# A change to a kernel

A Trainium2 kernel in raw Bass. Each change is traced through the code before it is run; then its result is given, and at the end why.

## The inputs

From the reference program:

~~~python
kernel_name = 'mk_prb_d1_jaxref_r8_0dc7c0'
_drawn_inputs = setup_inputs
def setup_inputs(seed: int=0):
    np.random.seed(seed)
    _w = jnp.asarray
    def _L0_attn_setup():
        import jax, jax.numpy as jnp
        import numpy as np
        HEADS = 16
        DIM_HEAD = 64
        RMS_EPS = 1e-12
        key = jax.random.key(seed)
        k1, k2, k3 = jax.random.split(key, 3)
        b, n, dim = (2, 256, 128)
        dim_inner = HEADS * DIM_HEAD
        x = jax.random.normal(k1, (b, n, dim), dtype=jnp.float32)
        gamma = jnp.ones((dim,), dtype=jnp.float32)
        w_qkv = jax.random.normal(k2, (dim, 3 * dim_inner), dtype=jnp.float32) * dim ** (-0.5)
        w_out = jax.random.normal(k3, (dim_inner, dim), dtype=jnp.float32) * dim_inner ** (-0.5)
        return {'x': x, 'gamma': gamma, 'w_qkv': w_qkv, 'w_out': w_out}
    _L0_attn_in = _L0_attn_setup()
    def _L0_ffn_setup():
        import jax, jax.numpy as jnp
        import numpy as np
        B, S, D, F, E = (2, 256, 128, 512, 8)
        LN_EPS = 1e-05
        def _layer_norm(x, gamma, beta):
            mu = jnp.mean(x, axis=-1, keepdims=True)
            var = jnp.mean(jnp.square(x - mu), axis=-1, keepdims=True)
            return (x - mu) * jax.lax.rsqrt(var + LN_EPS) * gamma + beta
        key = jax.random.key(seed)
        ks = jax.random.split(key, 8)
        def xavier(k, shape):
            fan_in, fan_out = (shape[-1], shape[-2])
            a = jnp.sqrt(6.0 / (fan_in + fan_out))
            return jax.random.uniform(k, shape, jnp.float32, -a, a)
        return {'tgt': jax.random.normal(ks[0], (B, S, D), jnp.float32), 'Wr': xavier(ks[1], (E, D)), 'br': jnp.zeros((E,), jnp.float32), 'W1': xavier(ks[2], (E, F, D)), 'b1': jnp.zeros((E, F), jnp.float32), 'W2': xavier(ks[3], (E, D, F)), 'b2': jnp.zeros((E, D), jnp.float32), 'gamma': jnp.ones((D,), jnp.float32), 'beta': jnp.zeros((D,), jnp.float32)}
    _L0_ffn_in = _L0_ffn_setup()
    _d = {'L0_attn_x': _L0_attn_in['x'], 'L0_attn_gamma': _L0_attn_in['gamma'], 'L0_attn_w_qkv': _L0_attn_in['w_qkv'], 'L0_attn_w_out': _L0_attn_in['w_out'], 'L0_ffn_Wr': _L0_ffn_in['Wr'], 'L0_ffn_br': _L0_ffn_in['br'], 'L0_ffn_W1': _L0_ffn_in['W1'], 'L0_ffn_b1': _L0_ffn_in['b1'], 'L0_ffn_W2': _L0_ffn_in['W2'], 'L0_ffn_b2': _L0_ffn_in['b2'], 'L0_ffn_gamma': _L0_ffn_in['gamma'], 'L0_ffn_beta': _L0_ffn_in['beta']}
    _x0 = _d['L0_attn_x']
    _d['L0_attn_x'] = jax.random.normal(jax.random.fold_in(jax.random.key(seed), 1), (4, 1024, 128), dtype=_x0.dtype)
    del _x0
    return _d
def setup_inputs(seed=0):
    import zlib
    import numpy as np
    out = dict(_drawn_inputs(seed))
    spreads = {'L0_attn_gamma': (1.0, 0.2),
     'L0_ffn_br': (0.0, 0.1),
     'L0_ffn_b1': (0.0, 0.1),
     'L0_ffn_b2': (0.0, 0.1),
     'L0_ffn_gamma': (1.0, 0.2),
     'L0_ffn_beta': (0.0, 0.1)}
    factors = {}
    for name, (base, spread) in spreads.items():
        noise = np.random.default_rng([zlib.crc32(name.encode()), seed]).standard_normal(out[name].shape)
        drawn = base * np.exp(spread * noise) if base else spread * noise
        out[name] = jnp.asarray(drawn.astype(out[name].dtype))
    for name, factor in factors.items():
        out[name] = (out[name] * factor).astype(out[name].dtype)
    return out
~~~

## The kernel

This version passes the check below. Parts that the changes do not touch are left out, as marked.

~~~python
from contextlib import ExitStack
import concourse.bass as bass
from concourse import mybir
ALU = mybir.AluOpType
ACT = mybir.ActivationFunctionType
AX_X = mybir.AxisListType.X
AX_XY = mybir.AxisListType.XY
F32 = mybir.dt.float32
F32R = mybir.dt.float32r
BF16 = mybir.dt.bfloat16
I32 = mybir.dt.int32
U32 = mybir.dt.uint32
P = 128
BANK = 512
LN_EPS = 1e-5
RMS_EPS = 1e-12
TINY = 1e-30
MASKED = -1e30
LOWEST = -3e38
def attention_and_experts(nc, x, attn_gamma, w_qkv, w_out, w_router, b_router,
                          w1, b1, w2, b2, ffn_gamma, ffn_beta, out):
    BATCH, SEQ, D = x.shape
    EXPERTS, FF, _ = w1.shape
    HEAD = 64
    HEADS = w_out.shape[0] // HEAD
    PAIRS = HEADS // 2
    TILES = SEQ // P
    ALL_TILES = BATCH * TILES
    GROUP = BANK // P
    FT = FF // P
    SCALE = float(HEAD) ** -0.5
    assert D == P and SEQ == 2 * BANK and FF == BANK and 2 * HEAD == P
    x_tiles = x.rearrange("b (t p) d -> p (b t) d", p=P)
    out_tiles = out.rearrange("b (t p) d -> p (b t) d", p=P)
    with ExitStack() as whole:
        def sb(ctx, name, shape, dt=F32):
            return ctx.enter_context(nc.sbuf_tensor(name, shape, dt))
        def ps(ctx, name, shape, dt=F32):
            return ctx.enter_context(nc.psum_tensor(name, shape, dt))
        def sem(name):
            return whole.enter_context(nc.semaphore(name))
        acc = sb(whole, "acc", [P, ALL_TILES, D])
# ... lines 43 to 74 left out
        CUT = [0, 12, ALL_TILES]
        REGIONS = len(CUT) - 1
        RT = [CUT[r + 1] - CUT[r] for r in range(REGIONS)]
        MOST = max(RT)
        REGION = [2 * n + EXPERTS - 1 for n in RT]
        FIRST_TILE = [sum(REGION[:r]) for r in range(REGIONS + 1)]
        SORTED = FIRST_TILE[REGIONS]
        ZERO_TILES = 6
        ZERO_CUT = [0, -(-REGION[0] // ZERO_TILES), SORTED // ZERO_TILES]
        assert SORTED % ZERO_TILES == 0
        sorted_x = nc.dram_tensor("sorted_x", [SORTED * P, D], F32).ap()
        sorted_y = nc.dram_tensor("sorted_y", [SORTED * P, D], F32).ap()
# ... lines 87 to 145 left out
        y_added = sem("y_added")
# ... lines 147 to 151 left out
        comb_step = sem("comb_step")
# ... lines 153 to 157 left out
        RESULTS = 3
        RSQRT_STEPS = 11
        def rsqrt_step(dve, n, v, y, t):
            if n == 0:
                return dve.tensor_scalar(t.bitcast(I32), v.bitcast(I32), 1, None, ALU.logical_shift_right)
            if n == 1:
                return dve.tensor_scalar(y.bitcast(I32), t.bitcast(I32), -1.0, float(0x5F3759DF), ALU.mult, ALU.add)
            if (n - 2) % 3 == 0:
                return dve.tensor_tensor(t, y, y, ALU.mult)
            if (n - 2) % 3 == 1:
                return dve.scalar_tensor_tensor(out=t, in0=t, scalar=-0.5, in1=v, op0=ALU.mult, op1=ALU.mult)
            return dve.scalar_tensor_tensor(out=y, in0=t, scalar=1.5, in1=y, op0=ALU.add, op1=ALU.mult)
        def qkv_weights(sp, hp):
            src = w_qkv.rearrange("d (s h c) -> d s h c", s=3, c=P)
            sp.dma_start(w_raw[:], src[:, :, bass.ds(hp, 1)].rearrange("d s h c -> d (s h) c")
                         ).then_inc(qkv_loaded, 16)
        def w_hi(act, hp):
            act.wait_ge(qkv_loaded, hp * 16 + 16)
            act.activation(wqk_hi[:], w_raw[:, 0:2], ACT.Copy).then_inc(wqk_hi_done, 1)
        def w_lo(dve, hp):
            dve.wait_ge(wqk_hi_done, hp + 1)
            dve.tensor_tensor(wqk_lo[:], w_raw[:, 0:2], wqk_hi[:].bitcast(F32),
                              ALU.subtract).then_inc(wqk_split, 1)
        with ExitStack() as ph1:
            LOAD = 3
            LOADS = [(a, min(a + LOAD, FIRST_TILE[r + 1]), r) for r in range(REGIONS)
# ... lines 184 to 188 left out
            def xn_of(t):
                return xn[:, t]
# ... lines 191 to 203 left out
            before = sb(ph1, "before", [P, EXPERTS, EXPERTS])
# ... lines 205 to 249 left out
            turned_rows = [tbank[:, 0:P], tbank[:, P:2 * P]]
            assert 3 * MOST * EXPERTS <= BANK
            per_batch = TILES // GROUP
            GROUPS0 = RT[0] // GROUP
            EARLY = 4
            ALL_GROUPS = ALL_TILES // GROUP
# ... lines 256 to 261 left out
            def tbank_counts(n, r):
                w = MOST * EXPERTS
                return tbank[:, (n + 1) * w:(n + 1) * w + RT[r] * EXPERTS].rearrange("p (t e) -> p t e", e=EXPERTS)
            def freed(u):
                return u // 4 + 1
            BESIDE = {}
            PAIR_AT = 34
            N_TURNED = ALL_GROUPS - EARLY
            def at_step(j, kind, *n):
                BESIDE.setdefault(j, []).append((kind, *n))
# ... lines 272 to 294 left out
            COPIES_AT = PAIR_AT + 16
# ... lines 296 to 300 left out
            SHIFT_AT = PAIR_AT + 34
            def expert_steps(eng, step):
                for j in range(SORTED + 3):
                    step(j, j, None)
            def has(j, i, tile):
                return i is not None or 0 <= j + tile < SORTED
            def expert_of(eng, tile):
                return eng.value_load(tile_expert[0:1, bass.ds(tile, 1)], min_val=0, max_val=EXPERTS - 1)
            def times(k, i, ring):
                return k // ring
            with nc.Block() as block:
                def lay_first_shift(sp):
                    sp.wait_ge(shift_turned, 1)
                    sp.dma_start(q_b0[0][HEAD:HEAD + 1, 0:BANK].bitcast(F32).rearrange("o (t p) -> o t p", p=P),
                                 shift[:, 0].bitcast(F32)).then_inc(shift_done[0], 16)
# ... lines 316 to 322 left out
                    def zero(r):
                        for i in range(ZERO_CUT[r], ZERO_CUT[r + 1]):
                            part = sorted_x[i * ZERO_TILES * P:(i + 1) * ZERO_TILES * P, :]
                            sp.dma_start(part.rearrange("(p a) d -> p (a d)", p=P), zeros[:]
                                         ).then_inc(zeroed[r], 16)
# ... lines 328 to 360 left out
                def _(pool):
# ... lines 362 to 411 left out
                    pool.wait_ge(beta_added, ALL_GROUPS)
                    pool.wait_ge(turned, len(units))
                    pool.wait_ge(nT_lowered, ALL_GROUPS)
                    for s in range(2):
# ... lines 416 to 419 left out
                def _(act):
# ... lines 421 to 428 left out
                    def normed(b):
                        act.wait_ge(xn_ready, (b + 1) * per_batch)
                        act.wait_ge(scale_ready, 1 if (b + 1) * TILES <= CUT[1] else 2)
                        for t in range(TILES):
                            ins = act.activation(nrm_parts[b % 2][:, t], xn_of(b * TILES + t), ACT.Copy,
                                                 scale=nscale[:, b * TILES + t:b * TILES + t + 1])
                        ins.then_inc(nrm_ready, 1)
# ... lines 436 to 457 left out
                    def exponentials(r):
                        act.wait_ge(exp_asked, r + 1)
                        act.activation(second[r][:], gap[r][:], ACT.Exp).then_inc(exp_done, 1)
                    act.wait_ge(small_loaded, 16 * 4)
                    for u in range(len(units)):
                        if units[u] == ("w1", 0):
                            normed(0)
# ... lines 465 to 520 left out
                    def rows_to_hi(j, k):
                        act.wait_ge(rows_turned, j + 1 + (LOAD + 1))
                        act.activation(rowsT_hi[:, k % 2], turned_rows[k % 2], ACT.Copy).then_inc(rows_hi, 1)
# ... lines 524 to 529 left out
                    def then(ins):
                        steps[0] += 1
                        ins.then_inc(dve_step, 1)
                        dve.wait_ge(dve_step, steps[0])
# ... lines 534 to 537 left out
                    def statistics(r):
                        for t in range(RT[r]):
                            if t == 0 or (CUT[r] + t) % TILES == 0:
                                dve.wait_ge(x_loaded[(CUT[r] + t) // TILES], 16)
                            ins = dve.bn_stats(stats[:, t], acc[:, CUT[r] + t])
                        then(ins)
                        for t in range(RT[r]):
                            ins = dve.bn_aggr(moments[:, t], stats[:, t])
                        then(ins)
# ... lines 547 to 567 left out
                    def lower(e):
                        u = at_unit[("w1", e)]
                        dve.wait_ge(act_read, w1_units.index(u) + 1)
                        dve.tensor_tensor(w1T_lo[:, e], bank[u % 4][:], w1T_hi[:, e].bitcast(F32),
                                          ALU.subtract).then_inc(bank_free[u % 4], 1)
# ... lines 573 to 622 left out
                    def experts_of(r):
                        n = REGION[r]
                        over = [P, n, EXPERTS]
                        dve.wait_ge(set_up, 6)
                        then(dve.tensor_tensor(past[:, 0:n], tile_no[:, 0:n].unsqueeze(2).broadcast_to(over),
                                               ends[r][:].unsqueeze(1).broadcast_to(over), ALU.is_ge))
                        then(dve.tensor_reduce(expert_f[:, 0:n], past[:, 0:n], AX_X, ALU.add))
                        dve.tensor_scalar(tile_expert[:, FIRST_TILE[r]:FIRST_TILE[r + 1]], expert_f[:, 0:n],
                                          float(EXPERTS - 1), None, ALU.min).then_inc((set_up, experts_known)[r], 1)
                    def weights_of(r):
                        toks = slice(CUT[r], CUT[r + 1])
                        dve.wait_ge(exp_done, r + 1)
                        then(dve.tensor_scalar(gap[r][:], second[r][:], 1.0, None, ALU.add))
                        then(dve.reciprocal(weights[:, 0, toks], gap[r][:]))
                        then(dve.tensor_tensor(weights[:, 1, toks], second[r][:], weights[:, 0, toks], ALU.mult))
# ... lines 638 to 655 left out
                    def rows_to_lo(j, k):
                        dve.wait_ge(rows_hi, j + 1)
                        dve.tensor_tensor(rowsT_lo[:, k % 2], turned_rows[k % 2], rowsT_hi[:, k % 2].bitcast(F32),
                                          ALU.subtract).then_inc(rows_split, 1)
# ... lines 660 to 714 left out
                def _(pe):
# ... lines 716 to 747 left out
                    def logits(g):
                        u = at_unit[("xn", g)]
                        r = 1 if g >= GROUPS0 else 0
                        pe.wait_ge(bank_free[u % 4], freed(u))
                        if g == GROUPS0:
                            pe.wait_ge(slots_ready, 1)
                        for q in range(GROUP):
                            ins = pe.matmul(lbank[:, g * GROUP + q - CUT[r]], xnT[:, g % 2, q * P:(q + 1) * P], wrT[:],
                                            start=True, stop=True)
                        ins.then_inc(logits_done, 1)
                    def count(r):
                        pe.wait_ge(chosen_ready, r + 1)
                        pe.matmul(tbank_counts(0, r), earlier[:], chosen[:, 0:RT[r]], start=True, stop=True)
                        pe.matmul(tbank_counts(1, r), ones[:], chosen[:, 0:RT[r]], start=True, stop=True).then_inc(counted, 1)
                    pe.wait_ge(small_loaded, 16 * 4)
                    pe.wait_ge(set_up, 5)
                    for u, (kind, n) in enumerate(units):
# ... lines 765 to 772 left out
                        if kind == "xn" and n in (GROUPS0 - 1, ALL_GROUPS - 1):
                            logits(n)
                    for u in range(len(units) - 4, len(units)):
                        pe.wait_ge(bank_free[u % 4], freed(u))
                    pe.wait_ge(set_up, 7)
# ... lines 778 to 780 left out
                    def turn_rows(j, k, i):
                        m, n = load_of[j]
                        if n == 0:
                            pe.wait_ge(rows_loaded[m % 2], m // 2 * 16 + 16)
                        pe.transpose(turned_rows[k % 2], rows[:, m % 2, n], ident[:]).then_inc(rows_turned, 1)
# ... lines 786 to 808 left out
                            pe.matmul(bank[k % 2][:], rowsT_hi[:, k % 2], w_hi, start=True, stop=False)
                            pe.matmul(bank[k % 2][:], rowsT_hi[:, k % 2], w_lo, start=False, stop=False)
                            pe.matmul(bank[k % 2][:], rowsT_lo[:, k % 2], w_hi, start=False,
                                      stop=True).then_inc(hidden_done, 1)
                        if has(j, i, -2):
                            pe.wait_ge(relu_done, j - 1)
                            pe.wait_ge(expert_copied, j - 3 + 4)
                            for f in range(FT):
                                ins = pe.matmul(obank[k % 2][:], hiddenT[:, (k - 2) % 2, f],
                                                w2T[:, bass.ds(e_out, 1), f].rearrange("p e d -> p (e d)"),
                                                start=(f == 0), stop=(f == FT - 1))
                            ins.then_inc(expert_out, 1)
                        for kind, *n in BESIDE.get(j, ()):
                            if kind == "turn":
                                g = n[0]
                                pe.wait_ge(nrm_scaled, 2 * (g - EARLY) + 2)
                                if g > EARLY:
                                    pe.wait_ge(spare_copied, g - EARLY)
                                for q in range(GROUP):
                                    ins = pe.transpose(spare[:, q * P:(q + 1) * P],
                                                       nrm_parts[g // 2 % 2][:, (g * GROUP + q) % TILES], ident[:])
                                ins.then_inc(spare_turned, 1)
                            elif kind == "project":
                                unit, w = n[0], n[0] // 2
                                cols = slice(unit % 2 * BANK, (unit % 2 + 1) * BANK)
                                if unit == 0:
                                    pe.wait_ge(nT_lowered, 2)
                                    pe.wait_ge(wqk_split, 1)
                                    pe.wait_ge(spare_copied, N_TURNED)
                                else:
                                    pe.wait_ge(lo_done, unit)
                                pe.matmul(spare[:], wqk_hi[:, w], nT_hi[:, cols], start=True, stop=False)
                                pe.matmul(spare[:], wqk_hi[:, w], nT_lo[:, cols], start=False, stop=False)
                                pe.matmul(spare[:], wqk_lo[:, w], nT_hi[:, cols], start=False,
                                          stop=True).then_inc(spare_turned, 1)
                            elif kind == "values":
                                if n[0] == 0:
                                    pe.wait_ge(lo_done, 4)
                                else:
                                    pe.wait_ge(v_done, 1)
                                for q in range(GROUP):
                                    t0 = (n[0] * GROUP + q) * P
                                    ins = pe.matmul(spare[:, q * P:(q + 1) * P], nT[:, t0:t0 + P], w_raw[:, 2],
                                                    start=True, stop=True)
                                ins.then_inc(spare_turned, 1)
                            elif kind == "max_scores":
                                m = n[0]
                                if m == 0:
                                    pe.wait_ge(v_done, 2)
                                    pe.wait_ge(copies_done, 64)
                                    pe.wait_ge(attn_consts, CONSTS0)
                                else:
                                    pe.wait_ge(max_taken, m)
                                w = (m + 1) * P
                                pe.matmul(spare[:, 0:w], q_a0[0][:, m * P:w], k_a0[0][:, 0:w], start=True, stop=False)
                                pe.matmul(spare[:, w - P:w], later[:], ident16[:], start=False,
                                          stop=True).then_inc(max_scores, 1)
                            elif kind == "shift":
                                pe.wait_ge(max_taken, GROUP)
                                pe.transpose(spare[0:GROUP, 0:P], row_max[:, 0, 0:GROUP],
                                             ident[:]).then_inc(spare_turned, 1)
                    expert_steps(pe, step)
        with ExitStack() as ph2:
            q_a = [q_a0, [sb(ph2, f"q_a1{s}", [P, SEQ], F32R) for s in range(2)]]
            k_a = [k_a0, [sb(ph2, f"k_a1{s}", [P, SEQ], F32R) for s in range(2)]]
            q_b = [[t[0:HEAD + 1, :] for t in q_b0],
                   [sb(ph2, f"q_b1{s}", [HEAD + 1, SEQ], F32R) for s in range(2)]]
            k_b = [[t[0:HEAD + 1, :] for t in k_b0],
                   [sb(ph2, f"k_b1{s}", [HEAD + 1, SEQ], F32R) for s in range(2)]]
            v_hi = [v_hi0, sb(ph2, "v_hi1", [P, TILES, 2, HEAD + 1], F32R)]
            v_lo = [v_lo0, sb(ph2, "v_lo1", [P, TILES, 2, HEAD], F32R)]
            RING = 6
            PROBS = 4
            probs = sb(ph2, "probs", [P, PROBS, BANK])
            p_hi = sb(ph2, "p_hi", [P, RING, BANK], F32R)
            p_lo = sb(ph2, "p_lo", [P, RING, BANK], F32R)
            raw = sb(ph2, "raw", [HEAD + 1, 2, 2, BANK])
            heads = sb(ph2, "heads", [P, SEQ])
            FOLD = 16
            den = sb(ph2, "den", [FOLD, 2, BANK // FOLD])
            inv = sb(ph2, "inv", [FOLD, 2, BANK // FOLD])
            scale = sb(ph2, "scale", [HEAD, 2, BANK])
            inv_rows = nc.dram_tensor("inv_rows", [2, BANK], F32).ap()
            wo = sb(ph2, "wo", [P, D])
            places = sb(ph2, "places", [P, 2 * GROUP], U32)
            two_y = sb(ph2, "two_y", [P, 2 * GROUP, D])
            x_row = sb(ph2, "x_row", [P, GROUP, D])
            gstat = sb(ph2, "gstat", [P, GROUP, 6])
            gmom = sb(ph2, "gmom", [P, GROUP, 2])
            gvar = sb(ph2, "gvar", [P, 3, GROUP])
            max_ps = ps(ph2, "max_ps", [P, 2, BANK])
            score_ps = [ps(ph2, f"score_ps{i}", [P, BANK]) for i in range(2)]
            head_ps = ps(ph2, "head_ps", [P, SEQ])
            misc_ps = [ps(ph2, f"misc_ps{i}", [P, BANK]) for i in range(2)]
            chunks = [(half, j, max(half * BANK, j * P))
                      for half, keys in ((0, (0, 3, 1, 2)), (1, (0, 7, 1, 6, 2, 5, 4, 3))) for j in keys]
            LAST = [3, 11]
            CH = len(chunks)
            DIAG = [q0 == j * P for _, j, q0 in chunks]
            WIDTH = [(half + 1) * BANK - q0 for half, _, q0 in chunks]
            LAG = 4
            CHAIN = [("fold", 5), ("invert", 8), ("store", 9), ("spread", 12), ("normalise", 16)]
            G = BATCH * 2
            ALL_HEADS = PAIRS * G
            ALL_PAIRS = PAIRS * BATCH
            max_parts = [(0, 0), (1, 1), (2, 0), (3, 1), (7, None), (6, None), (5, None), (4, None)]
            MAX_AT = [0, 1, 2, 3, 5, 7, 10, 11]
            FIRST_WIDE = {0: (4, 5), 1: (6,), 2: (7,)}
            FIRST_MAX_AT = [3, 4, 5, 6, 7, 8, 9, 10]
            PARTS = len(max_parts)
            BEFORE = [-1, -1, 0, 1, 3, 4, 5, 6]
            HALF_MAX = [3, PARTS - 1]
            assert CH % 2 == 0
            PROJECT_AT = [{1: 0, 2: 1, 3: 2, 5: 3, 6: 4, 10: 5}, {}]
            GATHER_AT = [(1, c) for c in (6, 7, 8, 9, 10, 11)] + [(2, c) for c in (1, 3, 5)]
            COMBINE = ([("centre", q) for q in range(GROUP)] + [("first", q) for q in range(GROUP)]
                       + [("second", q) for q in range(GROUP)] + [("stats", q) for q in range(GROUP)]
                       + [("moments", 0), ("variance", 0)] + [("rsqrt", n) for n in range(RSQRT_STEPS)]
                       + [("gamma", q) for q in range(GROUP)] + [("sum", q) for q in range(GROUP)])
            COMBINE_STEPS = len(COMBINE)
            COMBINE_AT = [(g, c) for g in (3, 4, 5, 6, 7) for c in (0, 1, 4, 6, 8, 9, 10, 11)][:COMBINE_STEPS]
            Y_AT = {11: 0, 22: 1}
            MISC_KINDS = ("project", "shift", "y")
            TAKEN_LATER = {"project_lo": "project", "add": "y"}
            def beside(at):
                g, c = at // CH, at % CH
                hp, r = g // G, g % G
                order = []
                if g < ALL_HEADS:
                    order.append(("score", g, c))
                if g == 0 and c in FIRST_WIDE:
                    order += [("max", 0, m) for m in FIRST_WIDE[c]]
                values = at >= LAG and (at - LAG) // CH < ALL_HEADS
                if values:
                    order.append(("pv", (at - LAG) // CH, (at - LAG) % CH))
                max_at = MAX_AT if g else FIRST_MAX_AT
                if g + 1 < ALL_HEADS and c in max_at:
                    order.append(("max", g + 1, max_at.index(c)))
                if values:
                    order.append(("pv_low", (at - LAG) // CH, (at - LAG) % CH))
                if c in PROJECT_AT[g % 2] and g // 2 + 1 < ALL_PAIRS:
                    order.append(("project", g // 2 + 1, PROJECT_AT[g % 2][c]))
                    order.append(("project_lo", *order[-1][1:]))
                p, since = (g - 2) // 2, (g % 2) * CH + c
                if 0 <= p < ALL_PAIRS - 1 and since in Y_AT:
                    order.append(("y", p, Y_AT[since]))
                    order.append(("add", p, Y_AT[since]))
                if g + 1 < ALL_HEADS and c == 8:
                    order.append(("shift", g + 1, 0))
                if g < ALL_HEADS and c == (0 if g else 2):
                    order.append(("shift", g, 1))
                for kind, lag in CHAIN:
                    if (at >= lag and (at - lag) // CH < ALL_HEADS and (at - lag) % CH in LAST
                            and at - lag != ALL_HEADS * CH - 1):
                        order.append((kind, (at - lag) // CH, LAST.index((at - lag) % CH)))
                if g < ALL_HEADS and (r, c) in GATHER_AT:
                    order.append(("gather", GATHER_AT.index((r, c)), hp))
                if g < ALL_HEADS and (r, c) in COMBINE_AT:
                    order.append(("combine", COMBINE_AT.index((r, c)), hp))
                if r == G - 3 and c == 10 and hp + 1 < PAIRS:
                    order.append(("weights", 0, hp + 1))
                return order
            def numbered(order):
                out_, place, n = [], {}, 0
                for o in order:
                    if o[0] in MISC_KINDS:
                        place[o] = n
                        out_.append((*o, n))
                        n += 1
                    elif o[0] in TAKEN_LATER:
                        out_.append((*o, place[(TAKEN_LATER[o[0]], *o[1:])]))
                    else:
                        out_.append((*o, None))
                return out_
            order = []
            for at in range(ALL_HEADS * CH + 2 * CH):
                order += beside(at)
            last, pair = ALL_HEADS - 1, ALL_PAIRS - 1
            order += [("y", pair, 0), ("add", pair, 0), ("broadcast", last, 1), ("invert_wide", last, 1),
                      ("normalise", last, 1), ("y", pair, 1), ("add", pair, 1)]
            order = numbered(order)
            misc_units = [o[:3] for o in order if o[0] in MISC_KINDS]
            def n_max(g, m):
                return g * PARTS + m
            def n_chunk(g, c):
                return g * CH + c
            def n_half(g, half):
                return g * 2 + half
            def n_y(p, n):
                return p * 2 + n
            def results_stored(eng):
                for n in range(RESULTS):
                    eng.wait_ge(expert_stored[n], 16 * (1 + len(range(n, SORTED, RESULTS))))
            with nc.Block() as block:
                @block.sync
                def _(sp):
                    def out_weights(hp):
                        sp.dma_start(wo[:], w_out[bass.ds(hp * P, P), :]).then_inc(wout_loaded, 16)
                    def fold_denominator(g, half):
                        sp.wait_ge(raw_out, n_half(g, half) + 1)
                        sp.dma_start(den[:, half], raw[HEAD:HEAD + 1, g % 2, half].rearrange("o (f n) -> o f n", f=FOLD)
                                     ).then_inc(den_folded[half], 16)
                    def store_inverse(g, half):
                        sp.wait_ge(inverted, n_half(g, half) + 1)
                        sp.dma_start(inv_rows[half].rearrange("(f n) -> f n", f=FOLD), inv[:, half]
                                     ).then_inc(inv_stored[half], 16)
                    def spread_inverse(g, half):
                        sp.wait_ge(inv_stored[half], 16 * g + 16)
                        sp.dma_start(scale[:, half], inv_rows[half].partition_broadcast(HEAD)
                                     ).then_inc(scale_spread[half], 16)
                    def copies(p):
                        i = p % 2
                        sp.wait_ge(hi_done, p * 8 + 8)
                        for s in range(2):
                            k_hi, q_hi = k_a[i][s][0:HEAD, :].bitcast(F32), q_a[i][s][0:HEAD, :].bitcast(F32)
                            sp.dma_start(k_a[i][s][HEAD:P, :].bitcast(F32), k_hi).then_inc(copies_done, 16)
                            sp.dma_start(q_b[i][s][0:HEAD, :].bitcast(F32), q_hi).then_inc(copies_done, 16)
                    out_weights(0)
                    def lay_shift(g, half):
                        sp.wait_ge(shift_turned, n_half(g, half) + 1)
                        row = q_b[g // 2 % 2][g % 2][HEAD:HEAD + 1, half * BANK:(half + 1) * BANK]
                        sp.dma_start(row.bitcast(F32).rearrange("o (t p) -> o t p", p=P),
                                     shift[:, half].bitcast(F32)).then_inc(shift_done[half], 16)
                    for kind, g, c, u in order:
                        if kind == "shift":
                            lay_shift(g, c)
                        elif kind == "project" and c == 3:
                            copies(g)
                        elif kind == "project" and c == 5 and g % BATCH == BATCH - 1 and g + 1 < ALL_PAIRS:
                            sp.wait_ge(misc_ready, u + 1)
                            qkv_weights(sp, g // BATCH + 1)
                        elif kind == "gather" and g == 0:
                            sp.wait_ge(group_taken, c + 1)
                            if c == 0:
                                results_stored(sp)
                            sp.dma_start(x_row[:], x_tiles[:, c * GROUP:(c + 1) * GROUP]).then_inc(x_again, 16)
                        elif kind == "fold":
                            fold_denominator(g, c)
                        elif kind == "store":
                            store_inverse(g, c)
                        elif kind == "spread":
                            spread_inverse(g, c)
                        elif kind == "y" and c == 1 and g % BATCH == BATCH - 1 and g + 1 < ALL_PAIRS:
                            sp.wait_ge(misc_ready, u + 1)
                            out_weights(g // BATCH + 1)
                    sp.wait_ge(comb_step, PAIRS * COMBINE_STEPS)
                    for p in range(BATCH):
                        for n in range(2):
# ... lines 1057 to 1071 left out
                            if c == 0 and n == 0:
                                results_stored(pool)
                            pool.sem_inc(waited, 1)
                            pool.indirect_dma_start(
                                two_y[:, n], None, sorted_y,
                                bass.IndirectOffsetOnAxis(ap=places[:, n:n + 1], axis=0)).then_inc(gathered, 16)
                        if kind == "score":
                            slot = n_chunk(g, c) % RING
                            pool.wait_ge(probs_ready, n_chunk(g, c) + 1 + 2)
                            w = WIDTH[c]
                            pool.tensor_tensor(p_lo[:, slot, 0:w], probs[:, n_chunk(g, c) % PROBS, 0:w],
                                               p_hi[:, slot, 0:w].bitcast(F32),
                                               ALU.subtract).then_inc(p_split, 1)
                @block.scalar
                def _(act):
                    act.sem_inc(probs_ready, 2)
                    def project(p, n, u):
                        i = p % 2
                        act.wait_ge(misc_ready, u + 1)
                        src = misc_ps[u % 2]
                        if n < 4:
                            dst, cols = (q_a, k_a)[n // 2][i], slice(n % 2 * BANK, (n % 2 + 1) * BANK)
                            for s in range(2):
                                act.activation(dst[s][0:HEAD, cols], src[s * HEAD:(s + 1) * HEAD, :],
                                               ACT.Copy).then_inc(hi_done, 1)
                        else:
                            t = (n - 4) * GROUP
                            act.activation(v_hi[i][:, t:t + GROUP, :, 0:HEAD],
                                           src[:].rearrange("p (t s c) -> p t s c", s=2, c=HEAD),
                                           ACT.Copy).then_inc(v_hi_done, 1)
                    def shifts(g, half, u):
                        act.wait_ge(misc_ready, u + 1)
                        act.activation(shift[:, half], misc_ps[u % 2][0:GROUP, 0:P], ACT.Copy,
                                       scale=-1.0).then_inc(shift_turned, 1)
                    for kind, g, c, u in order:
                        if kind == "score":
                            width = WIDTH[c]
                            act.wait_ge(scores_ready, n_chunk(g, c) + 1)
                            act.wait_ge(pv_done, n_chunk(g, c) + 1)
                            if n_chunk(g, c) >= PROBS:
                                act.wait_ge(p_split, n_chunk(g, c) - PROBS + 1)
                            for p, ring in ((probs, PROBS), (p_hi, RING)):
                                ins = act.activation(p[:, n_chunk(g, c) % ring, 0:width],
                                                     score_ps[n_chunk(g, c) % 2][:, 0:width], ACT.Exp,
                                                     scale=SCALE)
                            ins.then_inc(probs_ready, 1)
                        elif kind == "project":
                            project(g, c, u)
                        elif kind == "weights":
                            w_hi(act, c)
                        elif kind == "shift":
                            shifts(g, c, u)
                        elif kind == "pv_low" and c in LAST:
                            half = LAST.index(c)
                            cols = slice(half * BANK, (half + 1) * BANK)
                            act.wait_ge(pv_done, n_chunk(g, c) + 1 + RING)
                            if g >= 2:
                                act.wait_ge(normalised, n_half(g - 2, half) + 1)
                            act.activation(raw[:, g % 2, half], head_ps[0:HEAD + 1, cols],
                                           ACT.Copy).then_inc(raw_out, 1)
                @block.vector
                def _(dve):
                    def project(p, n, u):
                        i = p % 2
                        if n >= 4:
                            t = (n - 4) * GROUP
                            dve.wait_ge(v_hi_done, p * 2 + (n - 3))
                            dve.tensor_tensor(v_lo[i][:, t:t + GROUP],
                                              misc_ps[u % 2][:].rearrange("p (t s c) -> p t s c", s=2, c=HEAD),
                                              v_hi[i][:, t:t + GROUP, :, 0:HEAD].bitcast(F32),
                                              ALU.subtract).then_inc(v_done, 1)
                            return
                        cols = slice(n % 2 * BANK, (n % 2 + 1) * BANK)
                        src = misc_ps[u % 2]
                        for s in range(2):
                            dve.wait_ge(hi_done, p * 8 + (n * 2 + s + 1))
                            hi = (q_a, k_a)[n // 2][i][s][0:HEAD, cols].bitcast(F32)
                            lo = q_a[i][s][HEAD:P, cols] if n < 2 else k_b[i][s][0:HEAD, cols]
                            ins = dve.tensor_tensor(lo, src[s * HEAD:(s + 1) * HEAD, :], hi, ALU.subtract)
                        ins.then_inc(lo_done, 1)
                    def maximum(g, m):
                        t, bank = max_parts[m]
                        dve.wait_ge(max_scores, n_max(g, m) + 1)
                        if bank is None:
                            src, axes = max_ps[:, :, 0:(t + 1) * P // 2], AX_XY
                        else:
                            src, axes = max_ps[:, bank, 0:(t + 1) * P], AX_X
                        dve.tensor_reduce(row_max[:, g % 2, t:t + 1], src, axes, ALU.max).then_inc(max_taken, 1)
                    summed = [0]
                    added = [0]
                    def combine(hp, part):
                        step, q = COMBINE[part]
                        tile, one = hp * GROUP + q % GROUP, x_row[:, q % GROUP]
                        if part == 0:
                            dve.wait_ge(small2_loaded, 32)
                            dve.wait_ge(x_again, hp * 16 + 16)
                        dve.wait_ge(comb_step, hp * COMBINE_STEPS + part)
                        if step == "centre":
                            ins = dve.tensor_scalar(one, one, mean[:, tile:tile + 1], rstd[:, tile:tile + 1],
                                                    ALU.subtract, ALU.mult)
                        elif step in ("first", "second"):
                            n = 1 if step == "second" else 0
                            if n == 0 and q == 0:
                                dve.wait_ge(gathered, hp * (16 * 2 * GROUP) + 16 * 2 * GROUP)
                            ins = dve.scalar_tensor_tensor(out=one, in0=two_y[:, n * GROUP + q],
                                                           scalar=weights[:, n, tile:tile + 1], in1=one,
                                                           op0=ALU.mult, op1=ALU.add)
                        elif step == "stats":
                            ins = dve.bn_stats(gstat[:, q], one)
                        elif step == "moments":
                            for q in range(GROUP):
                                ins = dve.bn_aggr(gmom[:, q], gstat[:, q])
                        elif step == "variance":
                            ins = dve.tensor_scalar(gvar[:, 0], gmom[:, :, 1], LN_EPS, None, ALU.add)
                        elif step == "rsqrt":
                            ins = rsqrt_step(dve, q, gvar[:, 0], gvar[:, 1], gvar[:, 2])
                        elif step == "gamma":
                            ins = dve.scalar_tensor_tensor(out=one, in0=one, scalar=gmom[:, q, 0:1], in1=fgamma[:],
                                                           op0=ALU.subtract, op1=ALU.mult)
                        else:
                            if q == 0 and added[0]:
                                dve.wait_ge(y_added, added[0] + 2)
                            ins = dve.scalar_tensor_tensor(out=acc[:, tile], in0=one, scalar=gvar[:, 1, q:q + 1],
                                                           in1=acc[:, tile], op0=ALU.mult, op1=ALU.add)
                            summed[0] = hp * COMBINE_STEPS + part + 1
                        ins.then_inc(comb_step, 1)
                    def invert(g, half):
                        dve.wait_ge(den_folded[half], 16 * g + 16)
                        dve.reciprocal(inv[:, half], den[:, half]).then_inc(inverted, 1)
                    def normalise(g, half):
                        cols = slice(half * BANK, (half + 1) * BANK)
                        s = g % 2
                        if g == ALL_HEADS - 1 and half:
                            dve.wait_ge(wide_inverted, 1)
                        else:
                            dve.wait_ge(scale_spread[half], 16 * g + 16)
                        dve.tensor_tensor(heads[s * HEAD:(s + 1) * HEAD, cols], raw[0:HEAD, s, half], scale[:, half],
                                          ALU.mult).then_inc(normalised, 1)
                    def add_y(p, n, u):
                        tile0 = p % BATCH * TILES + n * GROUP
                        toks = slice(tile0, tile0 + GROUP)
                        dve.wait_ge(misc_ready, u + 1)
                        if summed[0]:
                            dve.wait_ge(comb_step, summed[0])
                        dve.tensor_tensor(acc[:, toks], misc_ps[u % 2][:].rearrange("p (t d) -> p t d", t=GROUP),
                                          acc[:, toks], ALU.add).then_inc(y_added, 1)
                        added[0] += 1
                    dve.sem_inc(pv_done, RING)
                    dve.sem_inc(y_added, 2)
                    for kind, g, c, u in order:
                        if kind == "max":
                            maximum(g, c)
                        elif kind == "project_lo":
                            project(g, c, u)
                        elif kind == "weights":
                            w_lo(dve, c)
                        elif kind == "invert":
                            invert(g, c)
                        elif kind == "invert_wide":
                            dve.wait_ge(den_broadcast, 1)
                            dve.reciprocal(scale[:, c], max_ps[0:HEAD, c]).then_inc(wide_inverted, 1)
                        elif kind == "normalise":
                            normalise(g, c)
                        elif kind == "add":
                            add_y(g, c, u)
                        elif kind == "gather" and g == 0:
                            dve.tensor_copy(places[:].rearrange("p (n q) -> p n q", n=2),
                                            slots[:, :, c * GROUP:(c + 1) * GROUP]).then_inc(group_taken, 1)
                        elif kind == "combine":
                            combine(c, g)
                @block.tensor
                def _(pe):
                    def misc_read(kind, g, n):
                        if kind == "project" and n < 4:
                            pe.wait_ge(lo_done, g * 4 + (n + 1))
                        elif kind == "project":
                            pe.wait_ge(v_done, g * 2 + (n - 3))
                        elif kind == "shift":
                            pe.wait_ge(shift_turned, n_half(g, n) + 1)
                        else:
                            pe.wait_ge(y_added, n_y(g, n) + 3)
                    def misc_bank(u):
                        if u >= 2:
                            misc_read(*misc_units[u - 2])
                        return misc_ps[u % 2]
                    def project(p, n, u):
                        toks = (p % BATCH) * SEQ
                        dst = misc_bank(u)
                        if n < 4:
                            w = n // 2
                            cols = slice(toks + n % 2 * BANK, toks + (n % 2 + 1) * BANK)
                            if n == 0 and p % BATCH == 0:
                                pe.wait_ge(wqk_split, p // BATCH + 1)
                            pe.matmul(dst[:], wqk_hi[:, w], nT_hi[:, cols], start=True, stop=False)
                            pe.matmul(dst[:], wqk_hi[:, w], nT_lo[:, cols], start=False, stop=False)
                            ins = pe.matmul(dst[:], wqk_lo[:, w], nT_hi[:, cols], start=False, stop=True)
                        else:
                            for q in range(GROUP):
                                t0 = toks + ((n - 4) * GROUP + q) * P
                                ins = pe.matmul(dst[:, q * P:(q + 1) * P], nT[:, t0:t0 + P], w_raw[:, 2],
                                                start=True, stop=True)
                        ins.then_inc(misc_ready, 1)
                    def max_scores_of(g, m):
                        i, s = g // 2 % 2, g % 2
                        t, bank = max_parts[m]
                        if m == 0 and s == 0:
                            pe.wait_ge(copies_done, g // 2 * 64 + 64)
                            pe.wait_ge(lo_done, g // 2 * 4 + 4)
                        if g or BEFORE[m] >= 0:
                            pe.wait_ge(max_taken, n_max(g, BEFORE[m]) + 1)
                        rows = q_a[i][s][:, t * P:(t + 1) * P]
                        for b in (0, 1) if bank is None else (bank,):
                            w = (t + 1) * P // 2 if bank is None else (t + 1) * P
                            k0 = b * w if bank is None else 0
                            last = bank is not None or b == 1
                            ins = pe.matmul(max_ps[:, b, 0:w], rows, k_a[i][s][:, k0:k0 + w],
                                            start=True, stop=not last)
                            if last:
                                ins = pe.matmul(max_ps[:, b, w - P:w], later[:], ident16[:], start=False, stop=True)
                        ins.then_inc(max_scores, 1)
                    def shifts(g, half, u):
                        dst = misc_bank(u)
                        pe.wait_ge(max_taken, n_max(g, HALF_MAX[half]) + 1)
                        pe.transpose(dst[0:GROUP, 0:P], row_max[:, g % 2, half * GROUP:(half + 1) * GROUP],
                                     ident[:]).then_inc(misc_ready, 1)
                    def score(g, c):
                        half, j, q0 = chunks[c]
                        i, s = g // 2 % 2, g % 2
                        dst = score_ps[(g * CH + c) % 2][:, 0:(half + 1) * BANK - q0]
                        keys, qs = slice(j * P, (j + 1) * P), slice(q0, (half + 1) * BANK)
                        pe.wait_ge(probs_ready, n_chunk(g, c) + 1)
                        if g == 2 and c == 0:
                            pe.wait_ge(attn_consts, CONSTS)
                        if j == 0:
                            pe.wait_ge(shift_done[half], 16 * g + 16)
                        pe.matmul(dst, k_a[i][s][:, keys], q_a[i][s][:, qs], start=True, stop=False)
                        ins = pe.matmul(dst, k_b[i][s][:, keys], q_b[i][s][:, qs], start=False, stop=not DIAG[c])
                        if DIAG[c]:
                            ins = pe.matmul(dst[:, 0:P], ident16[:], later[:], start=False, stop=True)
                        ins.then_inc(scores_ready, 1)
                    def values(g, c):
# ... lines 1313 to 1325 left out
                    def low_values(g, c):
                        half, j, q0 = chunks[c]
                        i, s = g // 2 % 2, g % 2
                        width = (half + 1) * BANK - q0
                        slot, cols = (g * CH + c) % RING, slice(q0, (half + 1) * BANK)
                        pe.wait_ge(p_split, n_chunk(g, c) + 1)
                        pe.matmul(head_ps[0:HEAD + 1, cols], v_hi[i][:, j, s], p_lo[:, slot, 0:width],
                                  start=False, stop=c in LAST).then_inc(pv_done, 1)
                    def project_out(p, n, u):
                        dst = misc_bank(u)
                        pe.wait_ge(normalised, n_half(2 * p + 1, n) + 1)
                        if p % BATCH == 0 and n == 0:
                            pe.wait_ge(wout_loaded, p // BATCH * 16 + 16)
                        for t in range(GROUP):
                            q0 = (n * GROUP + t) * P
                            ins = pe.matmul(dst[:, t * D:(t + 1) * D], heads[:, q0:q0 + P], wo[:],
                                            start=True, stop=True)
                        ins.then_inc(misc_ready, 1)
# ... lines 1344 to 1362 left out
_INS = ['L0_attn_x', 'L0_attn_gamma', 'L0_attn_w_qkv', 'L0_attn_w_out', 'L0_ffn_Wr', 'L0_ffn_br', 'L0_ffn_W1',
        'L0_ffn_b1', 'L0_ffn_W2', 'L0_ffn_b2', 'L0_ffn_gamma', 'L0_ffn_beta']
_OUTS = [((4, 1024, 128), 'float32')]
def kernel(**inputs):
# ... lines 1367 to 1372 left out
    for name in _INS:
        a = _np.ascontiguousarray(inputs[name])
        arrays[f"in_{name}_dram"] = a
        args.append(nc.dram_tensor(f"in_{name}_dram", a.shape, _mybir.dt.from_np(a.dtype), kind="ExternalInput").ap())
    for i, (shape, dtype) in enumerate(_OUTS):
        dt = _mybir.dt.from_np(_np.dtype(dtype))
        args.append(nc.dram_tensor(f"out_{i}_dram", shape, dt, kind="ExternalOutput").ap())
    attention_and_experts(nc, *args)
    r = _run(nc, [arrays], core_ids=[0])
    got = tuple(r.results[0][f"out_{i}_dram"] for i in range(len(_OUTS)))
    return got[0]
~~~

## The check

Each version is built for the chip and then run in the instruction-level simulator with its race detector on. The run must end, and the outputs must be finite and agree with the reference within bounds. A version can fail by a data race, a semaphore race, a deadlock, NaN or inf, wrong values, a read of memory that it has not written, or a refusal by the build. The simulator fills memory that was never written with NaN and refuses most reads of bytes that still belong to an earlier tile. The race detector takes semaphore waits and drains, with what follows from them, as order. Queue order serves between TensorE's matmuls and transposes, except in the row-tile case below; on another engine it does not order a compute instruction's write after an earlier compute instruction's read, whatever the distance. It also counts as data races, when nothing orders them, two engines on one PSUM bank and 32-partition quadrant, reads included; two matmuls from different row tiles of one tiling mode into one bank and quadrant; and two Pool instructions in which different Q7 cores both read or both write the same 16 partitions, the cores being counted from each operand's start partition. A wait on an engine's compute instruction covers its earlier compute instructions. Most reads of SBUF or PSUM bytes last written under another tensor's name are refused, padding included.

## Change 1, to the kernel above

~~~diff
--- before.py
+++ after.py
@@ -926,7 +926,10 @@
                        + [("moments", 0), ("variance", 0)] + [("rsqrt", n) for n in range(RSQRT_STEPS)]
                        + [("gamma", q) for q in range(GROUP)] + [("sum", q) for q in range(GROUP)])
             COMBINE_STEPS = len(COMBINE)
-            COMBINE_AT = [(g, c) for g in (3, 4, 5, 6, 7) for c in (0, 1, 4, 6, 8, 9, 10, 11)][:COMBINE_STEPS]
+            COMBINE_IN = {2: (6, 8, 11), 3: (0, 1, 2, 5, 6, 7, 8, 11), 4: (0, 4, 5, 6, 7, 10),
+                          5: (1, 4, 5, 6, 7, 8, 9, 11), 6: (0, 4, 5, 11), 7: (0, 1, 2, 4, 6, 8, 9, 11)}
+            COMBINE_AT = [(r, c) for r in sorted(COMBINE_IN) for c in COMBINE_IN[r]]
+            assert len(COMBINE_AT) == COMBINE_STEPS
             Y_AT = {11: 0, 22: 1}
             MISC_KINDS = ("project", "shift", "y")
             TAKEN_LATER = {"project_lo": "project", "add": "y"}
~~~

### Trace

1. The diff has one hunk. It replaces the regular `COMBINE_AT` list with one built from `COMBINE_IN` and asserts its length. The `(r, c)` slots at which `beside` emits `("combine", part, hp)` change. Touched through them: DVE order, `x_row`, `two_y`, `gstat`, `gmom`, `gvar`, `acc`, `comb_step`, and its position relative to `y_added`. No buffer, PSUM bank or shape changes.

2. Does the assert hold? GROUP = 512/128 = 4, so COMBINE has 4+4+4+4 for centre, first, second, stats, then 2, then 11 rsqrt, then 4+4: 37. COMBINE_IN holds 3+8+6+8+4+8 = 37. The assert holds and `index` gives parts 0 to 36 in rising time order, matching `dve.wait_ge(comb_step, hp * COMBINE_STEPS + part)`.

3. The new slots: centre at (2,6),(2,8),(2,11),(3,0); first at (3,1),(3,2),(3,5),(3,6); second at (3,7),(3,8),(3,11),(4,0); stats at (4,4) to (4,7); moments (4,10); variance (5,1); rsqrt from (5,4) to (6,11); gamma (7,0),(7,1),(7,2),(7,4); sum (7,6),(7,8),(7,9),(7,11). The old sums (parts 33 to 36) stood at (7,1),(7,4),(7,6),(7,8).

4. Can the earlier centre or first read early or hang? Gather entry 0 is at (1,6), the last at (2,5), all before (2,6). Centre waits `x_again, hp * 16 + 16`, and first waits `gathered` for all eight gathers. SP issues the x load after `group_taken`, which DVE raised at (1,6). Neither waits on a later DVE item in the printed lines; the Pool lines before its gather are partly left out. For the next hp, `group_taken` follows the previous hp's last sum on DVE, and a wait on it covers earlier DVE instructions, so reuse of `x_row` and `two_y` closes.

5. Are the statistics chained? Each part waits for all previous parts by `comb_step`, so `gstat`, `gmom` and `gvar` are ordered across parts at any spacing. That closes.

6. Now `acc`, which `sum` and `add_y` both update. `Y_AT = {11: 0, 22: 1}` with `since = (g % 2) * CH + c` puts adds at c = 11 of even g and c = 10 of odd g. In r = 7 an add falls at (7,10). Formerly all four sums preceded it; now sum q = 3 at (7,11) follows it. The guard is `if q == 0 and added[0]: dve.wait_ge(y_added, added[0] + 2)`, so only q = 0, at (7,6), waits, and that covers adds up to (6,11).

7. Do the tiles meet? At g = 8hp+7, p = (g-2)//2 = 4hp+2, so p % BATCH = 2 and n = 1: tile0 = 2*8 + 4 = 20, tiles 20 to 23. Sum q = 3 touches tile 4hp+3. For hp = 0 that is 3, disjoint; for hp = 7 it is 31, disjoint; for hp = 5 it is 23, an overlap. There g = 47 and p = 22, below 31, so the add is emitted.

8. Does a later wait close it? Sum 3 waits `comb_step` 5*37+36 = 221, which sum q = 2 raised at (7,9), ahead of the add. The add waits `comb_step, summed[0]`, also 221, which orders sum 2 before add, not add before sum 3.

9. Could another DVE wait between them imply `y_added`? At (7,11) DVE runs max part 7 and invert half 0. Max waits `max_scores`; PE's matmul for it waits `max_taken` of part 6, which DVE ran at (7,10) before the add, since "max" is appended ahead of "y". Invert waits `den_folded[0]`, from the fold at (7,8) fed by `raw_out` at (7,7). PE waits on `y_added` only in `misc_read`, two misc units later; PROJECT_AT[1] is empty and the next misc unit is the shift at (8,0). Nothing covers the add.

10. Is DVE queue order enough? The Trainium skill, on VectorE, says the DRAIN does not make a same-engine read-after-write safe. The add reads and writes `acc[:, 20:24]`; sum 3 reads and writes `acc[:, 23]`. The write after the add's read is also unordered by the check's rule.

11. The count, the `comb_step` chain and the gathers hold. The forecast is a data race on `acc` tile 23 at hp = 5, present on every schedule because no semaphore path exists. No deadlock or build refusal shows ahead of it.

Verdict before the run: it fails with a data race (chance of passing: 4 in 100).

### Result

The version failed with a data race.

~~~text
RaceCondition: Single-core race (core 0)
READ(acc) without proper synchronization with prior op WRITE(acc) which is DVE instruction #1590, but this READ is only synchronized with DVE instructions through #1589.
Prior Instruction I-20816 : DVE TensorTensor wait:S[comb_step]>=221 out=[dt.float32@acc_set+2560:[[4096, 128], [1, 512]]] in=[dt.float32@misc_ps1_set:[[512, 128], [1, 512]], dt.float32@acc_set+2560:[[4096, 128], [1, 512]]] op=AluOpType.add  update:S[y_added]++1
Current Instruction I-20822 : DVE TensorScalarPtr wait:S[comb_step]>=221 out=[dt.float32@acc_set+2944:[[4096, 128], [1, 128]]] in=[dt.float32@x_row_set+384:[[512, 128], [1, 128]], dt.float32@gvar_set+7:[[12, 128], [1, 1]], dt.float32@acc_set+2944:[[4096, 128], [1, 128]]] op0=AluOpType.mult reverse0=False op1=AluOpType.add reverse1=False apply_transpose=False is_tensor_scalar_addr=False is_scalar_tensor_tensor=True is_tensor_tensor_scan=False negate_second_output=False  update:S[comb_step]++1
~~~

## Trying a fix

Steps 6 to 8 found this. The prior TensorTensor is the add at (7,10) with hp = 5, writing `acc` offset 2560, tiles 20 to 23; the current instruction is sum q = 3 on 2944, tile 23. Both wait for `comb_step` 221. A repair must make every sum wait for the adds before it.

~~~diff
--- before.py
+++ after.py
@@ -1193,5 +1193,5 @@
                                                            op0=ALU.subtract, op1=ALU.mult)
                         else:
-                            if q == 0 and added[0]:
+                            if added[0]:
                                 dve.wait_ge(y_added, added[0] + 2)
                             ins = dve.scalar_tensor_tensor(out=acc[:, tile], in0=one, scalar=gvar[:, 1, q:q + 1],
~~~

Each sum now waits for `y_added` to reach the adds already traced on DVE plus the initial 2, so sum q = 3 at (7,11) follows the add's write. All counted increments come from earlier DVE instructions, so no cycle arises, and later adds increment only after the wait. The add's own `comb_step` wait orders the opposite direction. The remaining risk is a fault elsewhere in the moved schedule, which the chain and the gather waits make unlikely. Chance of passing: 94 in 100.

The patched version passed the check.

The run confirms the order that the patched guard supplies; the patched version was not run on a chip. The patch cures the fault and keeps every new slot. "A repair must make every sum wait" is too wide: the fault needed it only at q = 3, since no add falls between (7,6) and (7,9). At q = 3 it also waits at the seven other hp, where the tiles are disjoint.

## Why change 1 failed

The deciding rule is the check's: order comes from semaphore waits and drains, with what follows from them, and among compute instructions queue order serves only between TensorE's, except in the row-tile case. In the passing kernel all four sums, (7,1) to (7,8), follow the add at (6,11) and precede the one at (7,10), so one wait sufficed.

The Trainium skill, on VectorE, reports stale same-engine reads, but also that one intervening DVE op removed them. Here max part 7 and `invert` stand between, so harm on a chip is not indicated; not run.

The trace in hindsight. Steps 6 to 8 decided it, and they hold. Step 9 listed the DVE items between the add and sum 3 correctly. Step 10 cited the stale-read warning without the same page's remark that one intervening DVE op removes it, so the chip question stayed open there. Step 4 left the Pool lines before its gather aside as left out; the patched version, with the same slots, settles that in the simulator.

To carry over. When steps of one engine are moved to new slots, check whether a wait issued only at the first of them still stands after every same-engine update of the bytes they touch that now falls between them.
